# A change to a kernel

A Trainium2 kernel in raw Bass. Each change is traced through the code before it is run; then its result is given, and at the end why.

## The inputs

From the reference program:

~~~python
kernel_name = 'mk_vit_tower_d1_tok_img1024_r4_007efb'
~~~

The reference program's inputs, by name, type and shape:

~~~text
x: float32 [64, 3, 96, 96]
L0_tok_W: float32 [256, 768]
L0_tok_b: float32 [256]
L0_attn_g1: float32 [256]
L0_attn_b1: float32 [256]
L0_attn_Wa: float32 [256, 256]
L0_attn_ba: float32 [256]
L0_attn_Wb: float32 [256, 256]
L0_attn_bb: float32 [256]
L0_attn_Wc: float32 [256, 256]
L0_attn_bc: float32 [256]
L0_attn_g2: float32 [256]
L0_attn_b2: float32 [256]
L0_attn_W1: float32 [256, 1024]
L0_attn_bm1: float32 [1024]
L0_attn_W2: float32 [1024, 256]
L0_attn_bm2: float32 [256]
L0_ffn_w_q: float32 [256, 2048]
L0_ffn_bn_gamma: float32 [2048]
L0_ffn_bn_beta: float32 [2048]
L0_ffn_keys: float32 [8, 64, 2, 128]
L0_ffn_down_embed: float32 [4096, 256]
L0_ffn_up_embed: float32 [4096, 256]
~~~

## The kernel

This version passes the check below. Parts that the changes do not touch are left out, as marked.

~~~python
from contextlib import ExitStack
import numpy as np
import concourse.bass as bass
from concourse import mybir
ALU = mybir.AluOpType
ACT = mybir.ActivationFunctionType
AX_X = mybir.AxisListType.X
F32 = mybir.dt.float32
F16 = mybir.dt.float16
U32 = mybir.dt.uint32
P = 128
IMAGES, SEQ, DIM, PATCH = 64, 36, 256, 768
TOKENS = IMAGES * SEQ
TILES = TOKENS // P
HALVES = 2
BT = 3
BLK = BT * P
BPH = TILES // HALVES // BT
HT = BT * BPH
DC = DIM // P
KC = PATCH // P
HID = 1024
HC = HID // P
HEADS, NKEYS, TOPK = 8, 64, 8
PH = 2 * HEADS
QC = PH * P
PICKS = HEADS * TOPK
EA, EB = 128, 32
GB = 2
GT = GB * P
NBLK = TOKENS // GT
TURN_FIRST, TURN_AT = 11, 5
UP_FIRST = EB - 4
BQ = EB // 2
PAIRS = P // 2
PCH = PAIRS // 2
W_SCALE = 2.0 ** 15
EPS = 1e-5
STEPS = [("Y", 0), ("Y", 1), ("tG", 0), ("Y", 2), ("tG", 1), ("G", 0), ("tG", 2), ("G", 1), ("C", 0),
         ("G", 2), ("tM", 0), ("C", 1), ("Ma", 0), ("tM", 1), ("C", 2), ("Mb", 0), ("Ma", 1), ("tM", 2),
         ("Mb", 1), ("tF", 0), ("Ma", 2), ("S", 0), ("R", 0), ("Mb", 2), ("tF", 1), ("R", 1), ("tF", 2),
         ("R", 2)]
ROW_STEPS = [("Y", 0), ("Y", 1), ("Y", 2), ("G", 0), ("C", 0), ("G", 1), ("C", 1), ("G", 2), ("C", 2),
             ("M", 0), ("M", 1), ("M", 2)]
def numbered(*kinds):
    order = [s for s in STEPS if s[0] in kinds]
    return {s: n for n, s in enumerate(order)}, len(order)
ROW_USE, ROW_USES = numbered("Y", "Mb", "S")
COL_USE, COL_USES = numbered("tG", "tM", "tF", "C")
COLS_USE, COLS_USES = numbered("tG", "tM")
FREE_USE, FREES = numbered("tF", "C")
OUT_USE = {}
_n = 0
for _s in STEPS:
    if _s[0] in ("G", "Ma"):
        OUT_USE[_s] = _n
        _n += 3 * DC if _s[0] == "G" else HC
OUT_USES = _n
OB = 3
LOOP_CHAIN = 42
TOPK_LINKS, HOT_LINKS = 12, 4
assert OUT_USES % OB == 0
def vit_tower_kernel(nc, t):
    ctx = ExitStack()
    with ctx:
        def sem(name):
            return ctx.enter_context(nc.semaphore(name))
        def sb(name, shape, dt=F32):
            return ctx.enter_context(nc.sbuf_tensor(name, shape, dt))
        ps = ctx.enter_context(nc.psum_tensor("ps", [P, 8, 512], F32))
        down_w = sb("down_w", [P, DC, EB, EA])
        ident = sb("ident", [P, P])
        row_exp = sb("row_exp", [P, PICKS])
        neg_half = sb("neg_half", [P, PH])
        ARENA = 38144
        arena = sb("arena", [P, ARENA])
        at = [0]
        def carve(*shape, dt=F32):
            n = int(np.prod(shape)) // (2 if dt == F16 else 1)
            v = arena[:, at[0]:at[0] + n]
            at[0] += n
            assert at[0] <= ARENA, at[0]
            if dt != F32:
                v = v.bitcast(dt)
            if len(shape) == 2:
                v = v.rearrange("p (a b) -> p a b", a=shape[0])
            elif len(shape) == 3:
                v = v.rearrange("p (a b c) -> p a b c", a=shape[0], b=shape[1])
            elif len(shape) == 4:
                v = v.rearrange("p (a b c d) -> p a b c d", a=shape[0], b=shape[1], c=shape[2])
            return v
# ... lines 92 to 101 left out
        resid = carve(BPH, BT, DIM)
# ... lines 103 to 107 left out
        feat = carve(BPH, DC, BLK)
# ... lines 109 to 122 left out
        at[0] = 0
        up_w = carve(EB, DIM)
        iota_a = carve(EA, PCH, dt=F16)
        assert at[0] <= acts_at
        at[0] = acts_at
        acts = carve(2, EB, GT)
        hot_a = carve(2, EA, PCH, dt=F16)
        hot_b_hi = carve(2, 2 * EB, PCH, dt=F16)
        hot_b_lo = carve(2, 2 * EB, PCH, dt=F16)
        sims = carve(PH * NKEYS)
        pair_sums = carve(HEADS, TOPK * TOPK)
        out_row = carve(2, DIM)
        res_row = carve(2, DIM)
        picked = sims[:, :].rearrange("p (n j) -> p n j", j=TOPK)
        feat2 = sb("feat2", [P, 2, DC, GT])
        w_sim = sb("w_sim", [P, DC, PH * NKEYS])
# ... lines 139 to 150 left out
        mean_c = sb("mean_c", [P, DC])
# ... lines 152 to 155 left out
        q_scale = sb("q_scale", [P, PH])
        q_shift = sb("q_shift", [P, PH])
        q_tmp = sb("q_tmp", [P, PH])
        iota8 = sb("iota8", [P, TOPK])
        spare = sb("spare", [P, 1])
        zero_w = sb("zero_w", [P, P])
        iota_row = sb("iota_row", [P, EA], F16)
# ... lines 163 to 178 left out
        def row_slot(j):
            return ps[:, j // 2, (j % 2) * DIM:(j % 2) * DIM + DIM]
        def back_slot(j):
            return ps[:, 2 + j // 2, (j % 2) * DIM:(j % 2) * DIM + DIM]
        def col_slot(c):
            return ps[:, 2 + c, 0:BLK]
        def out_slot(n):
            return ps[:, 4 + n % OB, 0:BLK]
        moments = ps[:, 7, :]
        folded = ps[:, 2:6, :].rearrange("p a b -> p (a b)")
# ... lines 189 to 192 left out
        s_bar = sem("barrier_tables_in")
        s_tab = sem("down_table_in")
        s_up = sem("up_table_in")
        s_first_patch = [sem(f"first_patches_in{j}") for j in range(BT)]
        s_gatew = sem("gate_weights_in")
        s_mlpw = sem("mlp_weights_in")
        s_qw = sem("query_weights_in")
# ... lines 200 to 218 left out
        s_first = sem("first_column_ready")
# ... lines 220 to 226 left out
        s_bact = sem("barrier_act")
        s_qvf = sem("query_moment_free")
        s_f2 = [sem("features2_in0"), sem("features2_in1")]
        s_res = [sem("resid_in0"), sem("resid_in1")]
        s_sim = sem("sims_ready")
        s_simf = sem("sims_free")
        s_d = sem("down_ready")
        s_a = sem("acts_ready")
# ... lines 235 to 245 left out
        s_st = [sem("stored0"), sem("stored1")]
        block = ctx.enter_context(nc.Block())
        @block.sync
        def _(sp):
# ... lines 250 to 255 left out
            sp.dma_start(w_mlp1, t["w_mlp1"]).then_inc(s_mlpw, 16)
            sp.dma_start(w_mlp2, t["w_mlp2"]).then_inc(s_mlpw, 16)
            sp.dma_start(w_q, t["w_q"]).then_inc(s_qw, 16)
            sp.dma_start(down_w[:, :, :, :], t["down"]).then_inc(s_tab, 16)
            for k in range(BPH):
                sp.wait_ge(s_row, BT * (ROW_USE["Y", k] + 1))
                if k == 0:
# ... lines 263 to 282 left out
            for k in range(BPH):
                sp.wait_ge(s_sp2[k], 16 * (HALVES + 1))
                sp.wait_ge(s_sp1[k], 16 * (HALVES + 1))
            for r in range(2):
                sp.dma_start(res_row[:, r], t["resid"][:, r, :]).then_inc(s_res[r], 16)
            def block2(i, par, last):
                for r in range(2):
                    T = 2 * i + r
                    sp.wait_ge(s_of, T + 3)
                    sp.dma_start(t["out"][:, bass.ds(T, 1) if not isinstance(T, int) else slice(T, T + 1), :],
                                 out_row[:, r:r + 1, :]).then_inc(s_st[r], 16)
                    if not last:
                        sp.dma_start(res_row[:, r:r + 1, :],
                                     t["resid"][:, bass.ds(T + 2, 1) if not isinstance(T, int) else slice(T + 2, T + 3), :]) \
                            .then_inc(s_res[r], 16)
            def load2(i, par):
                sp.wait_ge(s_d, 16 * (i - 1))
                off = i * GT
                sp.dma_start(feat2[:, par], t["feat"][:, :, bass.ds(off, GT) if not isinstance(i, int) else slice(off, off + GT)]) \
                    .then_inc(s_f2[par], 16)
            for i in range(2):
                sp.wait_ge(s_sim, GB * (i + 1))
# ... lines 305 to 311 left out
            for i in range(NBLK - 3, NBLK):
                block2(i, i % 2, i == NBLK - 1)
            for r in range(2):
                sp.wait_ge(s_st[r], 16 + 16 * NBLK)
        @block.gpsimd
        def _(pool):
            chain = [0]
            def link(ins):
                chain[0] += 1
                ins.then_inc(s_pool, 1)
                pool.wait_ge(s_pool, chain[0])
            link(pool.memset(ident[:, :], 0.0))
            pool.affine_select(out=ident[:, :], in_=ident[:, :], compare_op=ALU.not_equal, fill=1.0,
                               base=0, pattern=[[-1, P]], channel_multiplier=1).then_inc(s_const, 1)
            pool.memset(row_exp[:, :], float(np.exp(1.0))).then_inc(s_const, 1)
            pool.memset(neg_half[:, :], -0.5).then_inc(s_const, 1)
            pool.iota(iota8[:, :], pattern=[[1, TOPK]], base=0, channel_multiplier=0,
                      allow_small_or_imprecise_dtypes=True).then_inc(s_const, 1)
            pool.iota(iota_row[:, :], pattern=[[1, EA]], base=0, channel_multiplier=0,
                      allow_small_or_imprecise_dtypes=True).then_inc(s_const, 1)
            pool.wait_ge(s_const, 5)
            def rstd_step(n):
                pool.wait_ge(s_var, n)
                pool.tensor_tensor(rstd[:, :], var_eps[:, :], neg_half[:, 0:BT], ALU.pow).then_inc(s_rstd, 1)
            with pool.Fori(0, HALVES) as hf:
                nv = [0]
                per_v = 4 * BPH
                def rstd_next():
                    nv[0] += 1
                    rstd_step(hf * per_v + nv[0])
                def centre(k):
                    pool.wait_ge(s_xn, hf * BPH + k + 1)
                    if k == 0:
                        pool.wait_ge(s_rowf, (hf * ROW_USES + ROW_USE["S", 0] + 2) * BT)
                    pool.tensor_tensor(centred[:, k], normed[:, k],
                                       shift.unsqueeze(1).to_broadcast([P, BT, DIM]), ALU.subtract) \
                        .then_inc(s_cen, 1)
                for kind, k in ROW_STEPS:
                    if kind == "Y":
                        rstd_next()
                        rstd_next()
                    elif kind == "C":
                        rstd_next()
                        pool.wait_ge(s_h2, hf * BPH + k + 1)
                        a = resid[:, k]
                        pool.tensor_tensor(a, a, embed[:, k], ALU.add).then_inc(s_pool, 1)
                        pool.wait_ge(s_pool, hf * BPH + k + 1 + chain[0])
                        pool.tensor_tensor(a, a, mlp_bias.unsqueeze(1).to_broadcast([P, BT, DIM]), ALU.add) \
                            .then_inc(s_base, 1)
                    elif kind == "M":
                        if k == 2:
                            centre(0)
                            centre(1)
                        rstd_next()
                centre(2)
                assert nv[0] == per_v
            pool.wait_ge(s_b, 4)
            pool.tensor_tensor(q_scale[:, :], q_vare[:, :], neg_half[:, :], ALU.pow).then_inc(s_bpool, 1)
            def exps_step(T):
                pool.wait_ge(s_ex, T + 1)
                pool.tensor_tensor(exps[:, :], row_exp[:, :], exps_in[:, :], ALU.pow).then_inc(s_e, 1)
            with pool.Fori(0, TILES) as T:
                exps_step(T)
        @block.scalar
        def _(act):
            loads = [("tok_b", tok_bias), ("pos", pos_row), ("mlp_b2", mlp_bias)]
            for name, dst in loads:
                act.dma_start(dst, t[name].to_broadcast([P, DIM])).then_inc(s_bp, 16)
            for name, dst in [("col_par", col_par[:, :, :]), ("gate_b", gate_bias[:, :, :]),
                              ("mlp_b1", hid_bias[:, :]), ("bn_par", bn_par[:, :, :])]:
# ... lines 382 to 386 left out
            with act.Fori(0, HALVES) as hf:
                for kind, k in STEPS:
# ... lines 389 to 404 left out
                    elif kind == "Ma":
                        for n in range(HC):
                            act.wait_ge(s_out, hf * OUT_USES + OUT_USE[kind, k] + n + 1)
                            nc.scalar.activation(hidden[:, n, :], out_slot(OUT_USE[kind, k] + n), ACT.Gelu,
                                                 bias=hid_bias[:, n:n + 1]).then_inc(s_outf, 1)
                    elif kind == "tF":
                        act.wait_ge(s_col, hf * COL_USES + COL_USE[kind, k] + 1)
                        act.wait_ge(s_sp2[k], hf * 16 + 16)
                        for c in range(DC):
                            ins = nc.scalar.activation(feat[:, k, c, :], col_slot(c), ACT.Copy,
                                                       accum_out=sums[:, c, bass.ds(hf * BPH + k, 1)])
                        ins.then_inc(s_colf, 1)
                        if k == 0:
                            act.wait_ge(s_colf, hf * FREES + FREE_USE[kind, k] + 2)
                            nc.scalar.activation(first_col[:, bass.ds(hf, 1), :],
                                                 feat[:, 0, :, 0:1].rearrange("p c o -> p o c"),
                                                 ACT.Copy).then_inc(s_first, 1)
                    elif kind == "S":
                        act.wait_ge(s_row, (hf * ROW_USES + ROW_USE[kind, 0] + 1) * BT)
                        nc.scalar.activation(shift, row_slot(0), ACT.Copy).then_inc(s_rowf, BT)
            def copy_turned(T):
                act.wait_ge(s_v, T + 1)
                for m in range(2):
                    p0 = m * PAIRS
                    ins = nc.scalar.activation(
                        turned[p0:p0 + PAIRS, :, :],
                        ps[p0:p0 + PAIRS, 6, 0:3 * P].rearrange("p (c n) -> p c n", c=3)[:, :, p0:p0 + PAIRS],
                        ACT.Copy)
                ins.then_inc(s_tv, 1)
            def gelus(i, par, first, end):
                for q in range(first, end):
                    act.wait_ge(s_d, 16 * i + q + 1)
                    nc.scalar.activation(acts[:, par, 2 * q:2 * q + 2, :],
                                         ps[:, q % 2, :].rearrange("p (b n) -> p b n", b=2),
                                         ACT.Gelu_apprx_tanh).then_inc(s_a, 1)
            act.wait_ge(s_cen, HALVES * BPH)
            gelus(0, 0, 0, BQ)
            act.wait_ge(s_bpe, 2)
            nc.scalar.activation(w_sim[:, :, :].rearrange("p c n -> p (c n)"), folded, ACT.Copy).then_inc(s_bact, 1)
            for k in range(BPH):
                act.wait_ge(s_sp1[k], 16 * (HALVES + 1))
                act.wait_ge(s_sp2[k], 16 * (HALVES + 1))
            gelus(1, 1, 0, TURN_FIRST)
            copy_turned(0)
            gelus(1, 1, TURN_FIRST, BQ)
            copy_turned(1)
            gelus(2, 0, 0, TURN_AT)
            copy_turned(2)
            gelus(2, 0, TURN_AT, BQ // 2)
            def full_block(i, par, more):
                copy_turned(2 * i + 1)
                gelus(i + 1, 1 - par, BQ // 2, BQ // 2 + TURN_AT)
                copy_turned(2 * i + 2)
                gelus(i + 1, 1 - par, BQ // 2 + TURN_AT, BQ)
                if more:
                    gelus(i + 2, par, 0, BQ // 2)
            with act.Fori(1, NBLK - 2, 2) as i:
                for n in range(2):
                    full_block(i + n, 1 - n, True)
            full_block(NBLK - 2, 1, False)
            copy_turned(TILES - 1)
        @block.tensor
        def _(pe):
# ... lines 468 to 476 left out
                def cols_free(step):
                    order = [x for x in STEPS if x in COL_USE]
                    before = order[order.index(step) - 1]
                    if before in COLS_USE:
                        pe.wait_ge(s_colsb, hf * COLS_USES + COLS_USE[before] + 1)
                    elif step == order[0]:
                        pe.wait_ge(s_colf, hf * FREES + 1)
                    else:
                        pe.wait_ge(s_colf, hf * FREES + FREE_USE[before] + 2)
                def turn(src, kind, k, ready):
                    pe.wait_ge(ready, hf * BPH + k + 1)
                    cols_free((kind, k))
                    for c in range(DC):
                        for j in range(BT):
                            ins = nc.tensor.transpose(col_slot(c)[:, j * P:(j + 1) * P],
                                                      src[:, k, j, c * P:(c + 1) * P], ident[:, :])
                    ins.then_inc(s_col, 1)
                def rows_free(kind, k, j):
                    pe.wait_ge(s_rowf, (hf * ROW_USES + ROW_USE[kind, k]) * BT + max(j + 1, 2))
# ... lines 496 to 561 left out
            def down(i, par, first, end):
                for q in range(first, end):
                    pe.wait_ge(s_a, 16 * i + q + 1)
                    for b in range(2):
                        for c in range(DC):
                            ins = nc.tensor.matmul(ps[:, q % 2, b * GT:(b + 1) * GT], down_w[:, c, 2 * q + b, :],
                                                   feat2[:, par, c, :], start=(c == 0), stop=(c == DC - 1))
                    ins.then_inc(s_d, 1)
            pe.sem_inc(s_a, 2)
            pe.wait_ge(s_tab, 16)
            pe.wait_ge(s_rowf, (HALVES * ROW_USES + 1) * BT)
            pe.wait_ge(s_b, 2)
            for c in range(DC):
                ins = nc.tensor.matmul(back_slot(0)[:, c * P:(c + 1) * P], delta[:, c:c + 1].to_broadcast([P, P]),
                                       ident[:, :], start=True, stop=True)
            ins.then_inc(s_bpe, 1)
            pe.wait_ge(s_f2[0], 16)
            down(0, 0, 0, 4)
            pe.wait_ge(s_qw, 16)
            pe.wait_ge(s_b, 3)
            for h in range(PH):
# ... lines 583 to 585 left out
                    ins = nc.tensor.matmul(ps[:, 4 + h % OB, 0:DIM + 1], w_q[:, c, h * P:(h + 1) * P],
                                           cov[:, c, :], start=(c == 0), stop=(c == DC - 1))
                ins.then_inc(s_mom, 1)
            down(0, 0, 4, BQ)
            pe.wait_ge(s_b, 6)
            pe.wait_ge(s_bar, 32)
            for c in range(DC):
# ... lines 593 to 608 left out
            def sim(i, par, tiles):
                for r in tiles:
                    pe.wait_ge(s_simf, 2 * i + r + 1)
                    for n in range(2):
                        for c in range(DC):
                            ins = nc.tensor.matmul(ps[:, 4 + n, :], feat2[:, par, c, r * P:(r + 1) * P],
                                                   w_sim[:, c, n * 512:(n + 1) * 512],
                                                   start=(c == 0), stop=(c == DC - 1))
                    ins.then_inc(s_sim, 1)
            def turn_picks(i, r):
                pe.wait_ge(s_pk, 2 * i + r + 1)
                pe.wait_ge(s_vf, 2 * i + r + 1)
                for m in range(3):
                    ins = nc.tensor.transpose(ps[:, 6, m * P:(m + 1) * P],
                                              picks[:, r, m, :, :].rearrange("p a b -> p (a b)"), ident[:, :])
                ins.then_inc(s_v, 1)
            def spread(i, r, between=None):
                for ch in range(PAIRS // 8):
                    if ch % 4 == 0:
                        pe.wait_ge(s_oh, (2 * i + r) * 2 + ch // 4 + 1)
                    pe.wait_ge(s_gf, (2 * i + r) * 8 + ch + 1)
                    for p in range(8):
                        tt = (ch % 4) * 8 + p
                        o = ps[:, 2 + ch % 2, p * 2 * EB:(p + 1) * 2 * EB]
                        nc.tensor.matmul(o, hot_a[:, ch // 4, :, tt], hot_b_hi[:, ch // 4, :, tt],
                                         start=True, stop=False)
                        ins = nc.tensor.matmul(o, hot_a[:, ch // 4, :, tt], hot_b_lo[:, ch // 4, :, tt],
                                               start=False, stop=True)
                    ins.then_inc(s_g, 1)
                    if between and ch % 2:
                        up(*between, UP_FIRST + ch // 2, UP_FIRST + ch // 2 + 1)
            def up(i, par, r, first, end):
                if first == 0:
                    pe.wait_ge(s_gf, (2 * i + r) * 8 + 8 + 2)
                    pe.wait_ge(s_of, 2 * i + r + 2)
                for b in range(first, end):
                    ins = nc.tensor.matmul(ps[:, 7, r * DIM:(r + 1) * DIM], acts[:, par, b, r * P:(r + 1) * P],
                                           up_w[:, b, :], start=(b == 0), stop=(b == EB - 1))
                if end == EB:
                    ins.then_inc(s_o, 1)
            sim(0, 0, [0])
            pe.wait_ge(s_f2[1], 16)
            down(1, 1, 0, 1)
            sim(0, 0, [1])
            down(1, 1, 1, TURN_FIRST)
# ... lines 654 to 660 left out
            sim(1, 1, [0])
            up(0, 0, 1, 0, UP_FIRST)
            sim(1, 1, [1])
            pe.wait_ge(s_f2[0], 32)
            down(2, 0, 0, TURN_AT)
            turn_picks(1, 0)
            down(2, 0, TURN_AT, BQ // 2)
            def full_block(i, par, loads):
                other = 1 - par
                spread(i, 0, (i - 1, other, 1))
                turn_picks(i, 1)
                up(i, par, 0, 0, UP_FIRST)
                spread(i, 1, (i, par, 0))
                sim(i + 1, other, [0])
                up(i, par, 1, 0, UP_FIRST)
                sim(i + 1, other, [1])
                down(i + 1, other, BQ // 2, BQ // 2 + TURN_AT)
                turn_picks(i + 1, 0)
                down(i + 1, other, BQ // 2 + TURN_AT, BQ)
                if loads is not None:
                    pe.wait_ge(s_f2[par], loads)
                    down(i + 2, par, 0, BQ // 2)
            with pe.Fori(1, NBLK - 2, 2) as i:
                for n in range(2):
                    full_block(i + n, 1 - n, i * 8 + (24 if n == 0 else 40))
            full_block(NBLK - 2, 1, None)
            last = NBLK - 1
            spread(last, 0, (last - 1, 1, 1))
            turn_picks(last, 1)
# ... lines 690 to 693 left out
        def _(dve):
            V = nc.vector
            V.memset(zero_w[:, :], 0.0).then_inc(s_dve, 1)
            def take_wait():
                return V.memset(spare[:, :], 0.0)
            for k in range(BPH):
                dve.sem_inc(s_sp1[k], 16)
            for r in range(2):
                dve.sem_inc(s_st[r], 16)
            dve.wait_ge(s_bp, 48)
            V.tensor_tensor(tok_bias, tok_bias, pos_row, ALU.add).then_inc(s_b, 1)
            dve.wait_ge(s_b, 1)
            with dve.Fori(0, HALVES) as hf:
                n_chain = [0]
                n_var = [0]
                def link(ins):
                    n_chain[0] += 1
                    ins.then_inc(s_dve, 1)
                    dve.wait_ge(s_dve, hf * LOOP_CHAIN + 1 + n_chain[0])
                def norm(src, dst, done):
                    for j in range(BT):
                        ins = V.bn_stats(stats[:, j, :], src[:, j, :])
                    link(ins)
                    take_wait()
                    for j in range(BT):
                        ins = V.bn_aggr(mv[:, j, :], stats[:, j, :])
                    link(ins)
                    V.tensor_scalar(var_eps[:, :], mv[:, :, 1], EPS, None, ALU.add).then_inc(s_var, 1)
                    n_var[0] += 1
                    dve.wait_ge(s_rstd, hf * (4 * BPH) + n_var[0])
                    for j in range(BT):
                        ins = V.tensor_scalar(dst[:, j, :], src[:, j, :], mv[:, j, 0:1], rstd[:, j:j + 1],
                                              ALU.subtract, ALU.mult)
                    if done is None:
                        link(ins)
                    else:
                        ins.then_inc(done, 1)
                for kind, k in ROW_STEPS:
# ... lines 732 to 764 left out
                        dve.wait_ge(s_colf, hf * FREES + FREE_USE[kind, k] + 2)
                        norm(resid[:, k], normed[:, k], s_h2)
                    elif kind == "M":
                        dve.wait_ge(s_base, hf * BPH + k + 1)
                        for j in range(BT):
                            dve.wait_ge(s_row, (hf * ROW_USES + ROW_USE["Mb", k]) * BT + max(j + 1, 2))
                            V.tensor_tensor(embed[:, k, j, :], row_slot(j), resid[:, k, j, :], ALU.add) \
                                .then_inc(s_rowf, 1)
# ... lines 773 to 776 left out
            done = [1 + HALVES * LOOP_CHAIN]
            def link(ins):
                done[0] += 1
                ins.then_inc(s_dve, 1)
                dve.wait_ge(s_dve, done[0])
            dve.wait_ge(s_colf, HALVES * FREES + 1)
            link(V.tensor_reduce(mean_c[:, :], sums[:, :, :], AX_X, ALU.add))
            link(V.tensor_scalar(mean_c[:, :], mean_c[:, :], 1.0 / TOKENS, None, ALU.mult))
            V.tensor_tensor(delta[:, :], mean_c[:, :], first_col[:, 0, :], ALU.subtract).then_inc(s_b, 1)
            dve.wait_ge(s_b, 2)
            dve.wait_ge(s_bpe, 1)
            dve.wait_ge(s_mom, HALVES * BPH)
            for c in range(DC):
                ins = V.tensor_scalar(outer[:, c, :], back_slot(0), delta[:, c:c + 1], None, ALU.mult)
            link(ins)
            link(V.tensor_copy(cov[:, :, DIM], mean_c[:, :]))
            V.scalar_tensor_tensor(out=cov[:, :, 0:DIM], in0=moments.rearrange("p (c n) -> p c n", c=DC),
                                   scalar=1.0 / TOKENS, in1=outer, op0=ALU.mult, op1=ALU.subtract) \
                .then_inc(s_b, 1)
            dve.wait_ge(s_bar, 32)
            dve.wait_ge(s_par, 16 * 4)
            for h in range(PH):
                dve.wait_ge(s_mom, HALVES * BPH + h + 1)
                if h:
                    dve.wait_ge(s_qvf, h)
# ... lines 802 to 859 left out
            def experts(r, lk):
                key_x, key_y = keys_xy[:, 0, :], keys_xy[:, 1, :]
                lk(V.tensor_scalar(upper[:, :], key_y, float(EB), None, ALU.is_ge))
                V.scalar_tensor_tensor(out=picks[:, r, 0, :, :],
                                       in0=key_x.unsqueeze(1).to_broadcast([P, 2, PICKS]), scalar=2.0,
                                       in1=upper[:, :].unsqueeze(1).to_broadcast([P, 2, PICKS]),
                                       op0=ALU.mult, op1=ALU.add)
                lk(V.scalar_tensor_tensor(out=picks[:, r, 1, 0, :], in0=upper[:, :], scalar=-float(EB),
                                          in1=key_y, op0=ALU.mult, op1=ALU.add))
                V.tensor_scalar(picks[:, r, 1, 1, :], picks[:, r, 1, 0, :], float(EB), None, ALU.add)
            def weights(T, r, lk):
                dve.wait_ge(s_e, T + 1)
                e3 = exps[:, :].rearrange("p (h k) -> p h k", h=HEADS)
                lk(V.tensor_reduce(norm_z[:, :], e3, AX_X, ALU.add))
                lk(V.reciprocal(inv_z[:, :], norm_z[:, :]))
                for m in range(2):
                    ins = V.scalar_tensor_tensor(out=picks[:, r, 2, m, :].rearrange("p (h k) -> p h k", h=HEADS),
                                                 in0=e3, scalar=W_SCALE,
                                                 in1=inv_z[:, :].unsqueeze(2).to_broadcast([P, HEADS, TOPK]),
                                                 op0=ALU.mult, op1=ALU.mult)
                ins.then_inc(s_pk, 1)
# ... lines 881 to 898 left out
            def products(i, par, r):
                dve.wait_ge(s_a, 16 * i + 16 + 2)
                for ch in range(PAIRS // 8):
                    dve.wait_ge(s_g, (2 * i + r) * 8 + ch + 1)
                    a = acts[:, par, :, r * P:(r + 1) * P].rearrange("p b (m t) -> p m b t", m=2)[
                        :, :, :, ch * 8:(ch + 1) * 8]
                    g = ps[:, 2 + ch % 2, :].rearrange("p (t m b) -> p m b t", m=2, b=EB)
                    V.tensor_tensor(a, a, g, ALU.mult).then_inc(s_gf, 1)
            def final(i, r):
                T = 2 * i + r
                dve.wait_ge(s_o, T + 1)
                dve.wait_ge(s_res[r], 16 * i + 16)
                dve.wait_ge(s_st[r], 16 * i + 16)
                V.scalar_tensor_tensor(out=out_row[:, r, :], in0=ps[:, 7, r * DIM:(r + 1) * DIM],
                                       scalar=1.0 / W_SCALE, in1=res_row[:, r, :], op0=ALU.mult,
                                       op1=ALU.add).then_inc(s_of, 1)
            def linker(first):
                n = [0]
                def lk(ins):
                    n[0] += 1
                    ins.then_inc(s_dve, 1)
                    dve.wait_ge(s_dve, first + n[0])
                return lk, n
            lk, n = linker(start_chain)
            def choices(i, par, lk):
                top_keys(2 * i + 2, lk)
                top_pairs(lk)
                experts(0, lk)
                top_keys(2 * i + 3, lk)
                weights(2 * i + 2, 0, lk)
                top_pairs(lk)
                experts(1, lk)
                hots(2 * i + 2, lk)
                weights(2 * i + 3, 1, lk)
# ... lines 933 to 947 left out
            def full_block(i, par, lk):
                products(i, par, 0)
                final(i - 1, 1)
                hots(2 * i + 1, lk)
                products(i, par, 1)
                final(i, 0)
                choices(i, par, lk)
# ... lines 955 to 970 left out
def kernel(x, L0_tok_W, L0_tok_b, L0_attn_g1, L0_attn_b1, L0_attn_Wa, L0_attn_ba, L0_attn_Wb, L0_attn_bb,
# ... lines 972 to 975 left out
    def rows(w):
        w = np.asarray(w)
        return w.reshape(-1, P, w.shape[1]).transpose(1, 0, 2)
    def columns(v):
        return np.asarray(v).reshape(-1, P).T
# ... lines 981 to 987 left out
    arrays = {
# ... lines 989 to 1000 left out
        "w_q_t": rows(w_q.T),
        "bn_par": np.stack([columns(L0_ffn_bn_gamma), columns(L0_ffn_bn_beta)], axis=1),
        "keys_t": np.asarray(L0_ffn_keys).transpose(3, 2, 0, 1).reshape(P, PH, NKEYS),
        "down": np.asarray(L0_ffn_down_embed).T.reshape(DC, P, EA, EB).transpose(1, 0, 3, 2),
        "up": np.asarray(L0_ffn_up_embed).reshape(EA, EB, DIM),
    }
    arrays = {"in_" + k: np.ascontiguousarray(v) for k, v in arrays.items()}
    nc = bacc.Bacc("TRN2", target_bir_lowering=False, num_devices=1)
    t = {k[3:]: nc.dram_tensor(k, v.shape, mybir.dt.from_np(v.dtype), kind="ExternalInput").ap()
         for k, v in arrays.items()}
    t["resid"] = nc.dram_tensor("resid_dram", (P, TILES, DIM), F32, kind="Internal").ap()
    t["feat"] = nc.dram_tensor("feat_dram", (P, DC, TOKENS), F32, kind="Internal").ap()
    out = nc.dram_tensor("out", (TOKENS, DIM), F32, kind="ExternalOutput").ap()
# ... lines 1014 to 1018 left out
~~~

## The check

Each version is built for the chip and then run in the instruction-level simulator with its race detector on. The run must end, and the outputs must be finite and agree with the reference within bounds. A version can fail by a data race, a semaphore race, a deadlock, NaN or inf, wrong values, a read of memory that it has not written, or a refusal by the build. The simulator fills memory that was never written with NaN and refuses most reads of bytes that still belong to an earlier tile.

## Change 1, to the kernel above

~~~diff
--- before.py
+++ after.py
@@ -34,8 +34,10 @@
 BQ = EB // 2
 PAIRS = P // 2
 PCH = PAIRS // 2
+X_SCALE = 2.0 ** 11
 W_SCALE = 2.0 ** 15
 EPS = 1e-5
+EXPONENT = 0x7F800000
 STEPS = [("Y", 0), ("Y", 1), ("tG", 0), ("Y", 2), ("tG", 1), ("G", 0), ("tG", 2), ("G", 1), ("C", 0),
          ("G", 2), ("tM", 0), ("C", 1), ("Ma", 0), ("tM", 1), ("C", 2), ("Mb", 0), ("Ma", 1), ("tM", 2),
          ("Mb", 1), ("tF", 0), ("Ma", 2), ("S", 0), ("R", 0), ("Mb", 2), ("tF", 1), ("R", 1), ("tF", 2),
@@ -49,6 +51,7 @@
 COL_USE, COL_USES = numbered("tG", "tM", "tF", "C")
 COLS_USE, COLS_USES = numbered("tG", "tM")
 FREE_USE, FREES = numbered("tF", "C")
+PART_PRODUCTS = [(w, x, c) for c in range(DC) for w, x in ((0, 0), (0, 1), (1, 0))]
 OUT_USE = {}
 _n = 0
 for _s in STEPS:
@@ -68,11 +71,13 @@
         def sb(name, shape, dt=F32):
             return ctx.enter_context(nc.sbuf_tensor(name, shape, dt))
         ps = ctx.enter_context(nc.psum_tensor("ps", [P, 8, 512], F32))
-        down_w = sb("down_w", [P, DC, EB, EA])
+        down_w = sb("down_w", [P, EB + 1, DC * EA])
+        down_parts = down_w[:, :, :].rearrange("p b n -> p (b n)").bitcast(F16) \
+            .rearrange("p (b h n) -> p b h n", b=EB + 1, h=2)
         ident = sb("ident", [P, P])
         row_exp = sb("row_exp", [P, PICKS])
         neg_half = sb("neg_half", [P, PH])
-        ARENA = 38144
+        ARENA = 37888
         arena = sb("arena", [P, ARENA])
         at = [0]
         def carve(*shape, dt=F32):
@@ -123,6 +128,8 @@
         at[0] = 0
         up_w = carve(EB, DIM)
         iota_a = carve(EA, PCH, dt=F16)
+        feat_parts = [carve(2, DC * GT, dt=F16)]
+        res_row = [carve(DIM)]
         assert at[0] <= acts_at
         at[0] = acts_at
         acts = carve(2, EB, GT)
@@ -131,8 +138,8 @@
         hot_b_lo = carve(2, 2 * EB, PCH, dt=F16)
         sims = carve(PH * NKEYS)
         pair_sums = carve(HEADS, TOPK * TOPK)
-        out_row = carve(2, DIM)
-        res_row = carve(2, DIM)
+        feat_parts.append(carve(2, DC * GT, dt=F16))
+        res_row.append(carve(DIM))
         picked = sims[:, :].rearrange("p (n j) -> p n j", j=TOPK)
         feat2 = sb("feat2", [P, 2, DC, GT])
         w_sim = sb("w_sim", [P, DC, PH * NKEYS])
@@ -156,6 +163,13 @@
         q_scale = sb("q_scale", [P, PH])
         q_shift = sb("q_shift", [P, PH])
         q_tmp = sb("q_tmp", [P, PH])
+        table_max = sb("table_max", [P, HALVES])
+        row_max = sb("row_max", [P, 1])
+        all_max = sb("all_max", [P, 1])
+        power = sb("power", [P, 1], U32)
+        inverse = sb("inverse", [P, 1], U32)
+        table_scale = sb("table_scale", [P, 1])
+        act_scale = sb("act_scale", [P, 1])
         iota8 = sb("iota8", [P, TOPK])
         spare = sb("spare", [P, 1])
         zero_w = sb("zero_w", [P, P])
@@ -193,6 +207,12 @@
         s_bar = sem("barrier_tables_in")
         s_tab = sem("down_table_in")
         s_up = sem("up_table_in")
+        s_scale = sem("table_scale_ready")
+        s_scaled = sem("table_scaled")
+        s_thi = sem("table_first_parts_ready")
+        s_split = sem("table_parts_ready")
+        s_fhi = sem("feature_first_parts_ready")
+        s_fsplit = sem("feature_parts_ready")
         s_first_patch = [sem(f"first_patches_in{j}") for j in range(BT)]
         s_gatew = sem("gate_weights_in")
         s_mlpw = sem("mlp_weights_in")
@@ -256,7 +276,7 @@
             sp.dma_start(w_mlp1, t["w_mlp1"]).then_inc(s_mlpw, 16)
             sp.dma_start(w_mlp2, t["w_mlp2"]).then_inc(s_mlpw, 16)
             sp.dma_start(w_q, t["w_q"]).then_inc(s_qw, 16)
-            sp.dma_start(down_w[:, :, :, :], t["down"]).then_inc(s_tab, 16)
+            sp.dma_start(down_w[:, 1:EB + 1, :], t["down"]).then_inc(s_tab, 16)
             for k in range(BPH):
                 sp.wait_ge(s_row, BT * (ROW_USE["Y", k] + 1))
                 if k == 0:
@@ -284,15 +304,16 @@
                 sp.wait_ge(s_sp2[k], 16 * (HALVES + 1))
                 sp.wait_ge(s_sp1[k], 16 * (HALVES + 1))
             for r in range(2):
-                sp.dma_start(res_row[:, r], t["resid"][:, r, :]).then_inc(s_res[r], 16)
+                sp.dma_start(res_row[r], t["resid"][:, r, :]).then_inc(s_res[r], 16)
             def block2(i, par, last):
                 for r in range(2):
                     T = 2 * i + r
                     sp.wait_ge(s_of, T + 3)
                     sp.dma_start(t["out"][:, bass.ds(T, 1) if not isinstance(T, int) else slice(T, T + 1), :],
-                                 out_row[:, r:r + 1, :]).then_inc(s_st[r], 16)
+                                 res_row[r].unsqueeze(1)).then_inc(s_st[r], 16)
                     if not last:
-                        sp.dma_start(res_row[:, r:r + 1, :],
+                        sp.wait_ge(s_st[r], 16 * i + 16)
+                        sp.dma_start(res_row[r].unsqueeze(1),
                                      t["resid"][:, bass.ds(T + 2, 1) if not isinstance(T, int) else slice(T + 2, T + 3), :]) \
                             .then_inc(s_res[r], 16)
             def load2(i, par):
@@ -312,7 +333,7 @@
             for i in range(NBLK - 3, NBLK):
                 block2(i, i % 2, i == NBLK - 1)
             for r in range(2):
-                sp.wait_ge(s_st[r], 16 + 16 * NBLK)
+                sp.wait_ge(s_st[r], 16 * NBLK)
         @block.gpsimd
         def _(pool):
             chain = [0]
@@ -365,13 +386,46 @@
                         rstd_next()
                 centre(2)
                 assert nv[0] == per_v
+            def split_table(q):
+                pool.wait_ge(s_d, q + 1)
+                scaled = down_w[:, bass.ds(2 * q + 1, 2), :]
+                pool.tensor_tensor(scaled, scaled, table_scale[:, :].unsqueeze(2).to_broadcast([P, 2, DC * EA]),
+                                   ALU.mult).then_inc(s_scaled, 1)
+                pool.wait_ge(s_scaled, q + 1)
+                for n in range(2):
+                    b = q * 2 + n
+                    hi = down_parts[:, bass.ds(b, 1), 0, :]
+                    pool.tensor_copy(hi, down_w[:, bass.ds(b + 1, 1), :]).then_inc(s_thi, 1)
+                    pool.wait_ge(s_thi, b + 1)
+                    pool.tensor_tensor(down_parts[:, bass.ds(b, 1), 1, :], down_w[:, bass.ds(b + 1, 1), :], hi,
+                                       ALU.subtract).then_inc(s_split, 1)
+            pool.wait_ge(s_scale, 1)
+            with pool.Fori(0, 4) as q:
+                split_table(q)
             pool.wait_ge(s_b, 4)
             pool.tensor_tensor(q_scale[:, :], q_vare[:, :], neg_half[:, :], ALU.pow).then_inc(s_bpool, 1)
+            with pool.Fori(4, BQ) as q:
+                split_table(q)
             def exps_step(T):
                 pool.wait_ge(s_ex, T + 1)
                 pool.tensor_tensor(exps[:, :], row_exp[:, :], exps_in[:, :], ALU.pow).then_inc(s_e, 1)
-            with pool.Fori(0, TILES) as T:
-                exps_step(T)
+            def split_features(i, par):
+                pool.wait_ge(s_fhi, i)
+                pool.tensor_tensor(feat_parts[par][:, 1, :], feat2[:, par].rearrange("p c n -> p (c n)"),
+                                   feat_parts[par][:, 0, :], ALU.subtract).then_inc(s_fsplit, 1)
+            split_features(1, 1)
+            exps_step(0)
+            exps_step(1)
+            split_features(2, 0)
+            exps_step(2)
+            exps_step(3)
+            with pool.Fori(1, NBLK - 2, 2) as i:
+                for n in range(2):
+                    split_features(i + n + 2, 1 - n)
+                    exps_step(2 * (i + n) + 2)
+                    exps_step(2 * (i + n) + 3)
+            exps_step(TILES - 2)
+            exps_step(TILES - 1)
         @block.scalar
         def _(act):
             loads = [("tok_b", tok_bias), ("pos", pos_row), ("mlp_b2", mlp_bias)]
@@ -411,14 +465,14 @@
                         act.wait_ge(s_col, hf * COL_USES + COL_USE[kind, k] + 1)
                         act.wait_ge(s_sp2[k], hf * 16 + 16)
                         for c in range(DC):
-                            ins = nc.scalar.activation(feat[:, k, c, :], col_slot(c), ACT.Copy,
+                            ins = nc.scalar.activation(feat[:, k, c, :], col_slot(c), ACT.Copy, scale=X_SCALE,
                                                        accum_out=sums[:, c, bass.ds(hf * BPH + k, 1)])
                         ins.then_inc(s_colf, 1)
                         if k == 0:
                             act.wait_ge(s_colf, hf * FREES + FREE_USE[kind, k] + 2)
                             nc.scalar.activation(first_col[:, bass.ds(hf, 1), :],
                                                  feat[:, 0, :, 0:1].rearrange("p c o -> p o c"),
-                                                 ACT.Copy).then_inc(s_first, 1)
+                                                 ACT.Copy, scale=1.0 / X_SCALE).then_inc(s_first, 1)
                     elif kind == "S":
                         act.wait_ge(s_row, (hf * ROW_USES + ROW_USE[kind, 0] + 1) * BT)
                         nc.scalar.activation(shift, row_slot(0), ACT.Copy).then_inc(s_rowf, BT)
@@ -431,37 +485,48 @@
                         ps[p0:p0 + PAIRS, 6, 0:3 * P].rearrange("p (c n) -> p c n", c=3)[:, :, p0:p0 + PAIRS],
                         ACT.Copy)
                 ins.then_inc(s_tv, 1)
-            def gelus(i, par, first, end):
+            def split_features(i, par, loads):
+                act.wait_ge(s_f2[par], loads)
+                nc.scalar.activation(feat_parts[par][:, 0, :], feat2[:, par].rearrange("p c n -> p (c n)"),
+                                     ACT.Copy).then_inc(s_fhi, 1)
+            def gelus(i, par, first, end, scale):
                 for q in range(first, end):
                     act.wait_ge(s_d, 16 * i + q + 1)
                     nc.scalar.activation(acts[:, par, 2 * q:2 * q + 2, :],
                                          ps[:, q % 2, :].rearrange("p (b n) -> p b n", b=2),
-                                         ACT.Gelu_apprx_tanh).then_inc(s_a, 1)
+                                         ACT.Gelu_apprx_tanh, scale=scale).then_inc(s_a, 1)
             act.wait_ge(s_cen, HALVES * BPH)
-            gelus(0, 0, 0, BQ)
+            gelus(0, 0, 0, BQ, 1.0 / X_SCALE)
+            act.wait_ge(s_scale, 1)
             act.wait_ge(s_bpe, 2)
-            nc.scalar.activation(w_sim[:, :, :].rearrange("p c n -> p (c n)"), folded, ACT.Copy).then_inc(s_bact, 1)
+            nc.scalar.activation(w_sim[:, :, :].rearrange("p c n -> p (c n)"), folded, ACT.Copy,
+                                 scale=1.0 / X_SCALE).then_inc(s_bact, 1)
             for k in range(BPH):
                 act.wait_ge(s_sp1[k], 16 * (HALVES + 1))
                 act.wait_ge(s_sp2[k], 16 * (HALVES + 1))
-            gelus(1, 1, 0, TURN_FIRST)
+            split_features(1, 1, 16)
+            back = act_scale[:, 0:1]
+            gelus(1, 1, 0, TURN_FIRST, back)
             copy_turned(0)
-            gelus(1, 1, TURN_FIRST, BQ)
+            gelus(1, 1, TURN_FIRST, BQ, back)
+            split_features(2, 0, 32)
             copy_turned(1)
-            gelus(2, 0, 0, TURN_AT)
+            gelus(2, 0, 0, TURN_AT, back)
             copy_turned(2)
-            gelus(2, 0, TURN_AT, BQ // 2)
-            def full_block(i, par, more):
+            gelus(2, 0, TURN_AT, BQ // 2, back)
+            def full_block(i, par, loads):
                 copy_turned(2 * i + 1)
-                gelus(i + 1, 1 - par, BQ // 2, BQ // 2 + TURN_AT)
+                if loads is not None:
+                    split_features(i + 2, par, loads)
+                gelus(i + 1, 1 - par, BQ // 2, BQ // 2 + TURN_AT, back)
                 copy_turned(2 * i + 2)
-                gelus(i + 1, 1 - par, BQ // 2 + TURN_AT, BQ)
-                if more:
-                    gelus(i + 2, par, 0, BQ // 2)
+                gelus(i + 1, 1 - par, BQ // 2 + TURN_AT, BQ, back)
+                if loads is not None:
+                    gelus(i + 2, par, 0, BQ // 2, back)
             with act.Fori(1, NBLK - 2, 2) as i:
                 for n in range(2):
-                    full_block(i + n, 1 - n, True)
-            full_block(NBLK - 2, 1, False)
+                    full_block(i + n, 1 - n, i * 8 + (24 if n == 0 else 40))
+            full_block(NBLK - 2, 1, None)
             copy_turned(TILES - 1)
         @block.tensor
         def _(pe):
@@ -563,9 +628,20 @@
                 for q in range(first, end):
                     pe.wait_ge(s_a, 16 * i + q + 1)
                     for b in range(2):
+                        for n, (w, x, c) in enumerate(PART_PRODUCTS):
+                            ins = nc.tensor.matmul(ps[:, q % 2, b * GT:(b + 1) * GT],
+                                                   down_parts[:, 2 * q + b, w, c * EA:(c + 1) * EA],
+                                                   feat_parts[par][:, x, c * GT:(c + 1) * GT],
+                                                   start=(n == 0), stop=(n == len(PART_PRODUCTS) - 1))
+                    ins.then_inc(s_d, 1)
+            def first_down(first, end):
+                for q in range(first, end):
+                    pe.wait_ge(s_a, q + 1)
+                    for b in range(2):
                         for c in range(DC):
-                            ins = nc.tensor.matmul(ps[:, q % 2, b * GT:(b + 1) * GT], down_w[:, c, 2 * q + b, :],
-                                                   feat2[:, par, c, :], start=(c == 0), stop=(c == DC - 1))
+                            ins = nc.tensor.matmul(ps[:, q % 2, b * GT:(b + 1) * GT],
+                                                   down_w[:, 1 + 2 * q + b, c * EA:(c + 1) * EA],
+                                                   feat2[:, 0, c, :], start=(c == 0), stop=(c == DC - 1))
                     ins.then_inc(s_d, 1)
             pe.sem_inc(s_a, 2)
             pe.wait_ge(s_tab, 16)
@@ -574,9 +650,11 @@
             for c in range(DC):
                 ins = nc.tensor.matmul(back_slot(0)[:, c * P:(c + 1) * P], delta[:, c:c + 1].to_broadcast([P, P]),
                                        ident[:, :], start=True, stop=True)
+            ins = nc.tensor.matmul(back_slot(1)[:, 0:P], row_max[:, 0:1].to_broadcast([P, P]), ident[:, :],
+                                   start=True, stop=True)
             ins.then_inc(s_bpe, 1)
             pe.wait_ge(s_f2[0], 16)
-            down(0, 0, 0, 4)
+            first_down(0, 4)
             pe.wait_ge(s_qw, 16)
             pe.wait_ge(s_b, 3)
             for h in range(PH):
@@ -586,7 +664,7 @@
                     ins = nc.tensor.matmul(ps[:, 4 + h % OB, 0:DIM + 1], w_q[:, c, h * P:(h + 1) * P],
                                            cov[:, c, :], start=(c == 0), stop=(c == DC - 1))
                 ins.then_inc(s_mom, 1)
-            down(0, 0, 4, BQ)
+            first_down(4, BQ)
             pe.wait_ge(s_b, 6)
             pe.wait_ge(s_bar, 32)
             for c in range(DC):
@@ -647,7 +725,8 @@
                 if end == EB:
                     ins.then_inc(s_o, 1)
             sim(0, 0, [0])
-            pe.wait_ge(s_f2[1], 16)
+            pe.wait_ge(s_split, EB)
+            pe.wait_ge(s_fsplit, 1)
             down(1, 1, 0, 1)
             sim(0, 0, [1])
             down(1, 1, 1, TURN_FIRST)
@@ -661,11 +740,11 @@
             sim(1, 1, [0])
             up(0, 0, 1, 0, UP_FIRST)
             sim(1, 1, [1])
-            pe.wait_ge(s_f2[0], 32)
+            pe.wait_ge(s_fsplit, 2)
             down(2, 0, 0, TURN_AT)
             turn_picks(1, 0)
             down(2, 0, TURN_AT, BQ // 2)
-            def full_block(i, par, loads):
+            def full_block(i, par, more):
                 other = 1 - par
                 spread(i, 0, (i - 1, other, 1))
                 turn_picks(i, 1)
@@ -677,13 +756,13 @@
                 down(i + 1, other, BQ // 2, BQ // 2 + TURN_AT)
                 turn_picks(i + 1, 0)
                 down(i + 1, other, BQ // 2 + TURN_AT, BQ)
-                if loads is not None:
-                    pe.wait_ge(s_f2[par], loads)
+                if more:
+                    pe.wait_ge(s_fsplit, i + 2)
                     down(i + 2, par, 0, BQ // 2)
             with pe.Fori(1, NBLK - 2, 2) as i:
                 for n in range(2):
-                    full_block(i + n, 1 - n, i * 8 + (24 if n == 0 else 40))
-            full_block(NBLK - 2, 1, None)
+                    full_block(i + n, 1 - n, True)
+            full_block(NBLK - 2, 1, False)
             last = NBLK - 1
             spread(last, 0, (last - 1, 1, 1))
             turn_picks(last, 1)
@@ -698,8 +777,6 @@
                 return V.memset(spare[:, :], 0.0)
             for k in range(BPH):
                 dve.sem_inc(s_sp1[k], 16)
-            for r in range(2):
-                dve.sem_inc(s_st[r], 16)
             dve.wait_ge(s_bp, 48)
             V.tensor_tensor(tok_bias, tok_bias, pos_row, ALU.add).then_inc(s_b, 1)
             dve.wait_ge(s_b, 1)
@@ -765,6 +842,12 @@
                         dve.wait_ge(s_colf, hf * FREES + FREE_USE[kind, k] + 2)
                         norm(resid[:, k], normed[:, k], s_h2)
                     elif kind == "M":
+                        if k == 2:
+                            dve.wait_ge(s_tab, 16)
+                            V.tensor_reduce(table_max[:, bass.ds(hf, 1)],
+                                            down_w[:, bass.ds(hf * (EB // HALVES) + 1, EB // HALVES), :]
+                                            .rearrange("p b n -> p (b n)"), AX_X, ALU.max,
+                                            apply_absolute_value=True)
                         dve.wait_ge(s_base, hf * BPH + k + 1)
                         for j in range(BT):
                             dve.wait_ge(s_row, (hf * ROW_USES + ROW_USE["Mb", k]) * BT + max(j + 1, 2))
@@ -779,9 +862,10 @@
                 done[0] += 1
                 ins.then_inc(s_dve, 1)
                 dve.wait_ge(s_dve, done[0])
+            link(V.tensor_reduce(row_max[:, :], table_max[:, :], AX_X, ALU.max))
             dve.wait_ge(s_colf, HALVES * FREES + 1)
             link(V.tensor_reduce(mean_c[:, :], sums[:, :, :], AX_X, ALU.add))
-            link(V.tensor_scalar(mean_c[:, :], mean_c[:, :], 1.0 / TOKENS, None, ALU.mult))
+            link(V.tensor_scalar(mean_c[:, :], mean_c[:, :], 1.0 / (TOKENS * X_SCALE), None, ALU.mult))
             V.tensor_tensor(delta[:, :], mean_c[:, :], first_col[:, 0, :], ALU.subtract).then_inc(s_b, 1)
             dve.wait_ge(s_b, 2)
             dve.wait_ge(s_bpe, 1)
@@ -793,6 +877,13 @@
             V.scalar_tensor_tensor(out=cov[:, :, 0:DIM], in0=moments.rearrange("p (c n) -> p c n", c=DC),
                                    scalar=1.0 / TOKENS, in1=outer, op0=ALU.mult, op1=ALU.subtract) \
                 .then_inc(s_b, 1)
+            link(V.tensor_reduce(all_max[:, :], back_slot(1)[:, 0:P], AX_X, ALU.max))
+            link(V.tensor_scalar(all_max[:, :], all_max[:, :], 2.0 ** -100, None, ALU.max))
+            link(V.tensor_scalar(power[:, :], all_max[:, :].bitcast(U32), EXPONENT, None, ALU.bitwise_and))
+            link(V.tensor_scalar(inverse[:, :], power[:, :], EXPONENT, None, ALU.bitwise_xor))
+            link(V.tensor_scalar(table_scale[:, :], inverse[:, :].bitcast(F32), 2.0 ** 13, None, ALU.mult))
+            V.tensor_scalar(act_scale[:, :], power[:, :].bitcast(F32), 2.0 ** -14 / X_SCALE, None, ALU.mult) \
+                .then_inc(s_scale, 1)
             dve.wait_ge(s_bar, 32)
             dve.wait_ge(s_par, 16 * 4)
             for h in range(PH):
@@ -908,9 +999,8 @@
                 T = 2 * i + r
                 dve.wait_ge(s_o, T + 1)
                 dve.wait_ge(s_res[r], 16 * i + 16)
-                dve.wait_ge(s_st[r], 16 * i + 16)
-                V.scalar_tensor_tensor(out=out_row[:, r, :], in0=ps[:, 7, r * DIM:(r + 1) * DIM],
-                                       scalar=1.0 / W_SCALE, in1=res_row[:, r, :], op0=ALU.mult,
+                V.scalar_tensor_tensor(out=res_row[r], in0=ps[:, 7, r * DIM:(r + 1) * DIM],
+                                       scalar=1.0 / W_SCALE, in1=res_row[r], op0=ALU.mult,
                                        op1=ALU.add).then_inc(s_of, 1)
             def linker(first):
                 n = [0]
@@ -1001,7 +1091,8 @@
         "w_q_t": rows(w_q.T),
         "bn_par": np.stack([columns(L0_ffn_bn_gamma), columns(L0_ffn_bn_beta)], axis=1),
         "keys_t": np.asarray(L0_ffn_keys).transpose(3, 2, 0, 1).reshape(P, PH, NKEYS),
-        "down": np.asarray(L0_ffn_down_embed).T.reshape(DC, P, EA, EB).transpose(1, 0, 3, 2),
+        "down": np.asarray(L0_ffn_down_embed).T.reshape(DC, P, EA, EB).transpose(1, 3, 0, 2)
+                .reshape(P, EB, DC * EA),
         "up": np.asarray(L0_ffn_up_embed).reshape(EA, EB, DIM),
     }
     arrays = {"in_" + k: np.ascontiguousarray(v) for k, v in arrays.items()}
~~~

### Trace

1. Hunks in order.
   - Constants: `X_SCALE`, `EXPONENT`, `PART_PRODUCTS` (6 products).
   - `down_w` becomes 33 slots of 256 words with an f16 view `down_parts`. `ARENA` drops to 37888. `feat_parts` and `res_row` are split over two arena places and `out_row` is gone.
   - Seven small tensors and six semaphores are added.
   - SP: the table goes to slots 1..32, and stores leave from `res_row`.
   - Pool: `split_table`, `split_features`, a reordered `exps_step`.
   - ACT: scales and `split_features`.
   - PE: `first_down`, f16 `down`, a row-max matmul in bank 2, waits on `s_split` and `s_fsplit`.
   - DVE: `table_max`, `row_max`, the exponent chain, in-place `final`, no `s_st` seed.
   - Host: table layout.

2. Arena words. Lower part: `up_w` 8192, `iota_a` 2048, parts 512, `res_row[0]` 256, which makes 11008. Upper part, old: 16384+4096+2048+2048+1024+512+512+512 = 27136. The old limit 38144 gives acts_at <= 11008. New upper: 26112+512+256 = 26880, and 11008+26880 = 37888. Both assertions hold with acts_at = 11008. The definition of acts_at is left out, but both tight sums agree on it. Table growth of 1 KiB is paid by the arena's 1 KiB; only a few words are added, and the full SBUF total cannot be formed.

3. Does the in-place table split overwrite unread data? Block b reads slot b+1 and writes slot b, whose f16 halves are 2*256 elements = 256 words.
   - q=0: scaling touches slots 1,2 after `s_d` >= 1, so `first_down` q=0 (slots 1,2) has finished. b=0 writes slot 0; b=1 writes slot 1, whose last reader is lo(0).
   - q=1: b=2 writes slot 2, last read by lo(1) and PE q=0.
   - q=15: b=31 reads slot 32.
   
   `pool.wait_ge(s_scaled, q + 1)` and `pool.wait_ge(s_thi, b + 1)` cover the reads after writes. The write of hi(b) after the read by lo(b-1) has no wait. Both run on the same partitions, and the Trainium skill (GPSIMD Engine Reference) says each core starts the next instruction only after its own share of the last, so no core overtakes itself.

4. Scale arithmetic. The matmul of broadcast `row_max` with `ident` puts row_max[n] in column n on every partition, so `all_max` is the global maximum. With exponent field E, `power` = 2^(E-127), and XOR gives field 255-E, `inverse` = 2/power. `table_scale` = 2^14/power, so scaled entries stay below 2^15, inside f16. `act_scale` = power*2^-14/2^11, exactly the inverse of both scales. In bit mode an immediate is a raw pattern, and 0x7F800000 is also exact in fp32. Normalised features times 2048 stay in f16 range unless one exceeds about 32, which 256-wide normalised rows do not approach after centring.

5. Other readers of scaled features. `sums` holds scaled sums, divided by `TOKENS * X_SCALE`. `first_col` is scaled back. `sim` uses `w_sim` with 1/X_SCALE. Block 0 uses the raw table and gelu scale 1/X_SCALE. Moments come from hidden PE lines; `centred` itself is not scaled.

6. Is `table_max` complete when `row_max` reads it? The reduce is unlinked, but later DVE adds follow, and Pool's `rstd_next()` for "M" shows a norm in the hidden lines 773-776, whose `link` waits on later DVE results. In-order DVE completion therefore closes it. `row_max` itself is linked before `s_b` reaches 2, which PE waits for. The loop gains no link, so `LOOP_CHAIN` stands. After the loop `done` counts six more; the definition of `start_chain` is left out.

7. Bank 2: `back_slot(1)` is columns 256..511, written after the frees behind `s_b` >= 2. DVE reads after `s_bpe` >= 1, whose increment sits on the later matmul. PE writes `folded` only after `s_b` >= 6, later in DVE order. No accumulation is open in the bank. In `down`, the b=0 group of six closes before b=1 starts.

8. Feature parts, by trip.
   - Block 1: ACT waits `s_f2[1]` 16, Pool `s_fhi` 1, PE `s_fsplit` 1.
   - Block 2: 32, 2, 2.
   - Loop i=1: block 3 waits 8+24 = 32 on par 1, block 4 waits 48 on par 0. i=5: block 7 waits 64, block 8 waits 80.
   
   Pool's loop covers blocks 3..8 and exps 4..15; 16 and 17 follow. Overwriting `feat_parts[par]` for i+2 follows ACT's own waits for all 16 `s_d` of block i. Overwriting `feat2[par]` by load i+2 waits `s_d` >= 16*(i+1), hence down(i), hence both splits of i. From block 1 on, `sim` reads are ordered through `s_fsplit`, which follows the load.

9. Can the earlier ACT wait for load i+2 close a cycle? That load needs down(i), sim(i) and at most stores up to i-1. From PE, `final(i-1, 1)` needs only `spread(i, 0)`, which PE does before `turn_picks(i, 1)`, and DVE does it before `choices`. Pool's exps 2i+2 waits for that split; DVE asks for it only in `choices(i)`. Prologue: load 2 needs `s_d` 16 and `s_sim` 2, both met while ACT runs gelus of block 1. Early part: `s_scale` is given after cov, and Pool's first four splits need `s_d` 4, reached before the query moments. PE's `s_split` 32 needs `s_d` 16, given by `first_down(4, BQ)`. No cycle appears. SP lines 305-311 are left out, but the old PE wait at the end of block i already rules out a later store before that load.

10. Residual rows: block i's final increments `s_of` to 2i+r+3, the store follows, `sp.wait_ge(s_st[r], 16 * i + 16)` is met by stores 0..i without the seed, then the reload raises `s_res` to 16(i+2). The final waits 16*9 = 144 for nine stores. In-place elementwise input and output match exactly.

11. What did words 10752..11007 hold when SP loads `res_row[0]`? SP first waits for both store semaphores of every k. If `feat` (2304 words) ends at acts_at, those waits free it. If a weight tile lay there, PE could still be reading it. The layout lines 92-122 are left out, so no fault can be shown. `feat_parts[0]` is written far later, after `s_d` 32. `feat_parts[1]` is written after `s_bpe` 2, when folding has ended.

12. Operands: f16 by f16 matmuls of 128x256 into fp32, Pool in SBUF only, one PSUM input per DVE instruction, [P,1] scale pointer on ACT after `act.wait_ge(s_scale, 1)`. The host reshape gives [P, EB, DC*EA] with p, b, c, a order, matching `c * EA`. Three products leave errors near 2^-22. The riskiest new access is the early DMA into `res_row[0]`. The forecast is a pass.

Verdict before the run: it passes the check (chance of passing: 80 in 100).

### Result

The version failed with a data race.

~~~text
RaceCondition: Single-core race (core 0)
WRITE(down_w) without proper synchronization with prior op READ(down_w) which is Pool instruction #56, but this WRITE is only synchronized with Pool instructions through #55.
Prior Instruction I-435 :  PL TensorTensor out=[dt.float16@down_w_set:R[Pool_tmp_440][[16896, 128], [1, 256]]] in=[dt.float32@down_w_set:R[Pool_tmp_424][[8448, 128], [1, 256]], dt.float16@down_w_set:R[Pool_tmp_432][[16896, 128], [1, 256]]] op=AluOpType.subtract  update:S[table_parts_ready]++1
Current Instruction I-442 :  PL TensorCopy out=[dt.float16@down_w_set:R[Pool_tmp_455][[16896, 128], [1, 256]]] in=[dt.float32@down_w_set:R[Pool_tmp_449][[8448, 128], [1, 256]]]  update:S[table_first_parts_ready]++1
~~~

## Trying a fix

The message sets two Pool instructions against each other. I-435, Pool #56, is the float16 subtract that raises `table_parts_ready`; it reads `down_w`. I-442 is the `tensor_copy` that raises `table_first_parts_ready`. In `split_table`, the subtract for b reads slot b + 1, and the next copy, for b + 1, writes its `hi` into that slot. At `n == 1` no wait stands between them: the latest one, on `s_thi`, reaches only the earlier copy, #55. At `n == 0` the wait on `s_scaled` covers the previous subtract. Step 3 of the trace saw the missing wait and excused it by per-core order, but the check needs a semaphore. The change's in-place `hi` copy set this off. The repair is a wait for b counts of `s_split` before that copy, which keeps the 33-slot layout.

~~~diff
--- before.py
+++ after.py
@@ -396,4 +396,5 @@
                     b = q * 2 + n
                     hi = down_parts[:, bass.ds(b, 1), 0, :]
+                    pool.wait_ge(s_split, b)
                     pool.tensor_copy(hi, down_w[:, bass.ds(b + 1, 1), :]).then_inc(s_thi, 1)
                     pool.wait_ge(s_thi, b + 1)
~~~

Before copy b, subtracts 0 to b - 1 have each raised `s_split`, so the new wait is always reachable and covers the last read of slot b. The subtract writing the same slot's second half follows it. PE's total of 32 is unchanged, and later increments follow the Pool wait. No space is added. The remaining risk is a second fault in the arena reuse, or in lines left out, that this race hid; a pass is likelier. Chance of passing: 77 in 100.

The patched version passed the check.

The pass confirms that a wait on `s_split` before the `hi` copy removes the reported race; nothing later in the check failed, though the patched version was not run on a chip. The patch cures the reported fault with a real wait, though a chip likely kept that order already, core by core. At `n == 0` the wait is redundant beside `s_scaled`.

## Why change 1 failed

The deciding rule shows in the detector's message: an overwrite of bytes that Pool has read needs a wait or an explicit drain that covers the read, even when both are Pool instructions. Before the change, Pool never touched `down_w` in the printed lines.

On a chip, every operand here starts at partition 0 with 128 partitions. The GPSIMD page has each core finish its own share before starting the next instruction, so likely only the checker objects (not run).

The trace in hindsight. Step 3 found the exact pair: "The write of hi(b) after the read by lo(b-1) has no wait." It closed this with "no core overtakes itself". That is an argument about the chip, but the check runs a race detector, and the argument was assumed to satisfy it. The printed code pointed the other way: `pool.wait_ge(s_scaled, q + 1)` and `pool.wait_ge(s_thi, b + 1)` order Pool against Pool on the same partitions, as does the `s_pool` wait between the two adds on `a` in step "C". Those guard reads after writes. The overwrite needed an ordering line as well, which the patched version supplies.

Step 3 also spoke of every b alike. The `s_scaled` wait already separates the even blocks from the preceding subtract, so only the copy at `n == 1` was exposed. Step 12 then placed the greatest risk in the DMA into `res_row[0]` and forecast a pass; the run failed at the overwrite that step 3 had dismissed.

To carry over. When a Pool instruction overwrites bytes that an earlier Pool instruction read, name the wait or explicit drain that covers that read, or the wait that covers a Pool compute instruction issued after it. Same-core order may protect the chip, but it does not satisfy this race detector.
